# A change to a kernel

A Trainium2 kernel in raw Bass. Each change is traced through the code before it is run; then its result is given, and at the end why.

## The inputs

From the reference program:

~~~python
kernel_name = 'mk_gnn_resnorm_d4_gnn_r8_7e25ef'
~~~

The reference program's inputs, by name, type and shape:

~~~text
x: float32 [6250, 64]
src: int32 [206250]
dst: int32 [206250]
edge_attr_32: float32 [206250, 32]
edge_weight: float32 [206250]
edge_weight_n2: float32 [206250]
L0_gnn_W_low: float32 [64, 64]
L0_gnn_W_high: float32 [64, 64]
L0_gnn_W_mlp: float32 [64, 64]
L0_gnn_av_low: float32 [64, 1]
L0_gnn_av_high: float32 [64, 1]
L0_gnn_av_mlp: float32 [64, 1]
L0_gnn_att_vec: float32 [3, 3]
L1_gnn_u: float32 [16, 1]
L1_gnn_W1: float32 [97, 128]
L1_gnn_b1: float32 [128]
L1_gnn_W2: float32 [128, 64]
L1_gnn_b2: float32 [64]
L2_gnn_g: float32 [64, 256]
L2_gnn_mu: float32 [4, 2]
L2_gnn_sigma: float32 [4, 2]
L2_gnn_root: float32 [64, 64]
L2_gnn_bias: float32 [64]
L3_gnn_W1: float32 [64, 160]
L3_gnn_b1: float32 [64]
L3_gnn_W2: float32 [64, 64]
L3_gnn_b2: float32 [64]
L3_gnn_w_ih: float32 [192, 64]
L3_gnn_w_hh: float32 [192, 64]
L3_gnn_b_ih: float32 [192]
L3_gnn_b_hh: float32 [192]
~~~

## The kernel

This version passes the check below. Parts that the changes do not touch are left out, as marked.

~~~python
import concourse.bass as bass
from concourse import mybir
from contextlib import ExitStack
P = 128
CB = 32
BE = P * CB
SC = 9
SR = P * SC
NR = 4
SUB = 7
D = 64
F = 32
RW = F + 4
AT_DST, AT_LOW, AT_HIGH, AT_SRC = F, F + 1, F + 2, F + 3
HID = 128
W = 128
WS = 160
MW = 40
TB = 7
BIG = 3.0e38
EPS = 1e-5
# ... lines 22 to 26 left out
AX = mybir.AxisListType.X
# ... lines 28 to 32 left out
    tiles = -(-(n + 1) // P)
    tiles = -(-tiles // TB) * TB
    z = Names()
    z.n, z.e, z.NBK, z.EP = n, e, blocks, blocks * BE
    z.NT, z.NP, z.NB = tiles, tiles * P, tiles // TB
# ... lines 38 to 41 left out
    z.pairs = max(1, -(-(z.EP - 3 * 2048) // 4096))
# ... lines 43 to 46 left out
def at(g, size=1):
    return bass.ds(g * size, size)
def wait(eng, sem, value):
    if isinstance(value, int) and value <= 0:
        return
    eng.wait_ge(sem, value)
# ... lines 53 to 58 left out
def over_blocks(eng, blocks, body):
    if blocks > 1:
        with eng.Fori(0, blocks - 1) as b:
            body(b, True)
    body(blocks - 1, False)
def make(nc, ctx):
    def sb(name, shape, dt=fp32):
        return ctx.enter_context(nc.sbuf_tensor(name, shape, dt))
    def ps(name, shape, dt=fp32):
        return ctx.enter_context(nc.psum_tensor(name, shape, dt))
    def sem(name):
        return nc.alloc_semaphore(name)
    return sb, ps, sem
# ... lines 72 to 74 left out
        sb, ps, sem = make(nc, ctx)
# ... lines 76 to 98 left out
        ones_set = sem("ones_set")
# ... lines 100 to 114 left out
            def _(act):
                act.dma_start(src_g[:, :], a["src_rows"].rearrange("(g e) -> g e", g=NBK)).then_inc(rows_loaded, 16)
                act.dma_start(dst_i[:, :], a["dst_pc"]).then_inc(dst_loaded, 16)
                act.wait_ge(lo_ready, 1)
                act.dma_start(a["lo_d"], lo_b[:, :]).then_inc(lo_out, 16)
                act.wait_ge(lo_out, 16)
# ... lines 121 to 186 left out
    NT, NBK, HC = z.NT, z.NBK, CB // 2
    BK = 8
    with ExitStack() as ctx:
        sb, ps, sem = make(nc, ctx)
# ... lines 191 to 222 left out
        deg = ps("deg", [P, 512])[0:1, :]
# ... lines 224 to 525 left out
def grouping(nc, z, k, a):
    G = NR * z.NBK
    with ExitStack() as ctx:
        sb, ps, sem = make(nc, ctx)
# ... lines 530 to 535 left out
        first = ps("group_first", [P, 512])[:, 0:G]
# ... lines 537 to 540 left out
            def _(sp):
                for e, r in enumerate((0, SR - 1)):
                    sp.dma_start(ends[:, e, :, :], rows[:, :, r, AT_DST:AT_DST + 2]).then_inc(ends_in, 16)
            @block.tensor
            def _(pe):
                pe.wait_ge(ends_ready, 1)
                nc.tensor.matmul(first, k.ones[0:1, :], ends_f[:, 0, :], start=True, stop=True).then_inc(first_ready, 1)
# ... lines 548 to 604 left out
        sb, ps, sem = make(nc, ctx)
        row = [sb(f"r0_row{j}", [P, SC, RW]) for j in range(3)]
        xs = [sb(f"r0_x{j}", [P, SC, D]) for j in range(3)]
# ... lines 608 to 614 left out
        deg = sb("r0_deg", [1, z.NC])
        cols = [sb(f"r0_cols{j}", [1, MW], i32) for j in range(3)]
# ... lines 617 to 622 left out
        deg_turned, through = sem("r0_deg_turned"), sem("r0_through")
# ... lines 624 to 629 left out
        deg_in, free, val_ready, ones_set, deg_done, deg_out = (
            sem(n) for n in ("r0_deg_in", "r0_free", "r0_val_ready", "r0_ones_set", "r0_deg_done", "r0_deg_out"))
# ... lines 632 to 665 left out
            def _(act):
                count = n_windows(act, k)
                def body(n, m, b, j, r):
                    before = windows_before(act, z, k, m)
                    with act.Fori(0, count) as w:
                        act.wait_ge(onehot_ready[j], before + m + w + 1)
                        nc.scalar.activation(hot16[j][:, :], onehot[j][:, :, :].rearrange("p c w -> p (c w)"),
                                             ACT.Copy).then_inc(hot16_ready[j], 1)
                over_rounds(act, z, k, body)
# ... lines 675 to 746 left out
    mean = s[:, 0:TB]
    var = s[:, TB:2 * TB]
# ... lines 749 to 765 left out
def norm_scalar(nc, act, s, b, eps_in, eps_out):
    act.wait_ge(eps_in, b + 1)
    nc.scalar.activation(s[:, 2 * TB:3 * TB], s[:, TB:2 * TB], ACT.Sqrt).then_inc(eps_out, 1)
def layer0_nodes(nc, z, k, a):
    with ExitStack() as ctx:
        sb, ps, sem = make(nc, ctx)
# ... lines 772 to 777 left out
        xt = sb("xt", [D, TB * P])
        agg = sb("agg", [P, TB * P])
# ... lines 780 to 788 left out
        consts_in, x_in, staged, mm, relu, feats, sig, logit, expd, eps_in, eps_out, done = (
            sem(n) for n in ("consts_in", "x0_in", "staged", "branches_ready", "relu_ready", "feats_ready",
                             "sigmoid_ready", "logits_ready", "exp_ready", "var_ready", "std_ready", "x1_ready"))
        xt_in = sem("xt_in")
# ... lines 793 to 820 left out
                def stage(b):
                    sc.activation(agg[:, :], k.acc0[:, at(b, TB * P)], ACT.Copy).then_inc(staged, 1)
# ... lines 823 to 894 left out
        sb, ps, sem = make(nc, ctx)
# ... lines 896 to 905 left out
    NT = z.NT
    with ExitStack() as ctx:
        sb, ps, sem = make(nc, ctx)
        incl = sb("incl_t", [P, NT + 1])
        pairs = sb("pairs_f", [P, 1])
# ... lines 911 to 919 left out
            def _(pe):
                nc.tensor.matmul(below[:, :], k.after[:, :], k.cnt_sec[:, :], start=True, stop=True).then_inc(sums, 1)
                nc.tensor.matmul(total[:, :], k.ones[:, :], k.cnt_sec[:, :], start=True, stop=True).then_inc(sums, 1)
            @block.gpsimd
            def _(pool):
                pool.iota(steps_i[:, :], pattern=[[4096, z.pairs]], base=3 * 2048, channel_multiplier=0).then_inc(iotas, 1)
                pool.iota(trash_i[:, :], pattern=[[P, 3 * SC]], base=z.SR4, channel_multiplier=1).then_inc(iotas, 1)
# ... lines 927 to 958 left out
    NT = z.NT
    with ExitStack() as ctx:
        sb, ps, sem = make(nc, ctx)
# ... lines 962 to 966 left out
        lo = sb("s_lo", [P, SC])
        hi = sb("s_hi", [P, SC])
# ... lines 969 to 980 left out
        turned = ps("s_turned", [P, 2, 1024], bf16)
# ... lines 982 to 1044 left out
                def spread(n, j):
                    act.wait_ge(keys_ready, n + 1)
                    sc.activation(keys[:, :, :], key[j][:, :].unsqueeze(2).to_broadcast([P, SC, P]), ACT.Copy).then_inc(bc_in, 1)
                def copies(n):
                    act.wait_ge(turned_ready, n + 1)
                    sc.activation(lo_hot[:, 0:8 * P], turned[:, 0, :], ACT.Copy).then_inc(lo_hot_ready, 1)
                    sc.activation(lo_hot[:, 8 * P:SC * P], turned[:, 1, 0:(SC - 8) * P], ACT.Copy).then_inc(lo_hot_ready, 1)
# ... lines 1052 to 1061 left out
                def spread(n):
                    pe.wait_ge(bc_in, n + 1)
                    for c in range(SC):
                        last = mm(key_bc[:, c // 4, (c % 4) * P:(c % 4 + 1) * P], keys[:, c, :], k.ident[:, :], start=True, stop=True)
                    last.then_inc(bc_ready, 1)
# ... lines 1067 to 1151 left out
    S = TU * P
    with ExitStack() as ctx:
        sb, ps, sem = make(nc, ctx)
# ... lines 1155 to 1168 left out
        laid, key_laid, turned, keys_ready, same_ready, cut_ready, scanned, back_ready, st_ready, starts = (
            sem(n) for n in ("laid_out", "key_laid_out", "turned", "keys_ready", "same_ready", "cut_ready", "scanned", "back_ready", "st_ready", "store_starts"))
        with nc.Block() as block:
            @block.sync
            def _(sp):
                pairs = scan_pairs(sp, z, k)
                def step(j, b):
                    wait(sp, laid, j - 1)
                    wait(sp, key_laid, j - 1)
                    sp.sem_inc(starts, 1)
                    for q in range(4):
                        sp.dma_start(ld[b][:, q, :], quarter(a["sorted_d"], z, pairs, q, j)).then_inc(ld_in[b], 16)
                over_pairs(sp, pairs, step)
# ... lines 1182 to 1277 left out
def layer1_nodes(nc, z, k, a):
    Z = 3 * F + 2
    NB = z.NB
    with ExitStack() as ctx:
        sb, ps, sem = make(nc, ctx)
        ends = sb("ends", [P, z.NT, 2 * F])
        w1 = sb("l1_w1", [Z, HID])
        w2 = sb("l1_w2", [HID, D])
        b2 = sb("l1_b2", [P, D])
# ... lines 1287 to 1305 left out
        mean = part[:, 1, 0:TB]
        ends_in = [sem(f"ends_in{b}") for b in range(NB)]
        consts_in, edge_in, zb_ready, zt_ready, zt_copied, ht_ready, ht_copied, o_ready, o_read, eps_in, eps_out = (
            sem(n) for n in ("l1_consts", "edge_in", "zb_ready", "zt_ready", "zt_copied", "ht_ready", "ht_copied",
                             "o_ready", "o_read", "l1_var_ready", "l1_std_ready"))
        halves = ((0, 4), (4, TB))
        with nc.Block() as block:
# ... lines 1313 to 1324 left out
            def _(pool):
                for t in range(z.NT):
                    pool.indirect_dma_start(ends[:, t, :], None, a["scan_d"][:, :],
                                            bass.IndirectOffsetOnAxis(ap=k.end_i[:, t:t + 1], axis=0)).then_inc(ends_in[t // TB], 16)
            @block.vector
            def _(dve):
# ... lines 1331 to 1373 left out
                def features(b):
                    out, tiles = zb[b % 2], slice(b * TB, (b + 1) * TB)
# ... lines 1376 to 1389 left out
                def finish(b):
                    x = block_of(k, b)
                    var, std = s[:, 0:TB], s[:, TB:2 * TB]
# ... lines 1393 to 1417 left out
            def _(pe):
                def turn(b):
                    pe.wait_ge(zb_ready, b + 1)
                    for t in range(TB):
                        last = nc.tensor.transpose(zt_ps[:, t // 4, (t % 4) * P:(t % 4 + 1) * P], zb[b % 2][:, t, :], k.ident[:, :])
                    last.then_inc(zt_ready, 1)
# ... lines 1424 to 1439 left out
            def _(act):
# ... lines 1441 to 1445 left out
                def root(b):
                    act.wait_ge(eps_in, b + 1)
                    sc.activation(s[:, TB:2 * TB], s[:, 0:TB], ACT.Sqrt).then_inc(eps_out, 1)
# ... lines 1449 to 1456 left out
def block_of(k, b):
    return k.x[:, at(b, TB * D)].rearrange("p (t d) -> p t d", d=D)
def layer2(nc, z, k, a):
    with ExitStack() as ctx:
        sb, ps, sem = make(nc, ctx)
# ... lines 1462 to 1470 left out
def layer2_tables(nc, z, k, a):
    with ExitStack() as ctx:
        sb, ps, sem = make(nc, ctx)
# ... lines 1474 to 1476 left out
        root = sb("root_deg", [P, z.NT])
# ... lines 1478 to 1482 left out
        consts_in, deg_ready, root_ready, diff_ready, gain_ready, scaled_ready, starts = (
            sem(n) for n in ("l2_consts", "late_deg_ready", "root_ready", "diff_ready", "gain_ready", "scaled_ready", "l2_starts"))
        xg_ready, xg_out, part_ready, left_ready = (sem(n) for n in ("xg_ready", "xg_out", "part_ready", "left_ready"))
        with nc.Block() as block:
            @block.sync
            def _(sp):
                sp.dma_start(mu[:, :, :], a["L2_gnn_mu"].unsqueeze(0).to_broadcast([P, 4, 2])).then_inc(consts_in, 16)
                sp.dma_start(sigma[:, :, :], a["L2_gnn_sigma"].unsqueeze(0).to_broadcast([P, 4, 2])).then_inc(consts_in, 16)
                sp.wait_ge(xg_ready, 2)
                sp.dma_start(a["xg_d"].rearrange("(t p) w -> p t w", p=P), xg[:, :, :]).then_inc(xg_out, 16)
                sp.wait_ge(xg_out, 16)
            @block.gpsimd
            def _(pool):
                pool.tensor_copy(xg[:, :, 0:D], k.x[:, :].rearrange("p (t d) -> p t d", d=D)).then_inc(xg_ready, 1)
# ... lines 1497 to 1514 left out
            def _(dve):
# ... lines 1516 to 1543 left out
                def scale(b):
                    for kk in range(4):
                        v.tensor_tensor(scaled[b % 2][:, :, kk, :], block_of(k, b),
                                        gain[:, 0, b * TB:(b + 1) * TB, kk:kk + 1].to_broadcast([P, TB, D]),
                                        ALU.mult).then_inc(scaled_ready, 1)
                def rest(b, s, source):
# ... lines 1550 to 1560 left out
def layer2_edges(nc, z, k, a):
    NBK, NT = z.NBK, z.NT
    NS = NT // SUB
    with ExitStack() as ctx:
        sb, ps, sem = make(nc, ctx)
        row = [sb(f"g_row{j}", [P, SC, RW]) for j in range(3)]
        xs = [sb(f"g_x{j}", [P, SC, D + 4]) for j in range(3)]
# ... lines 1568 to 1573 left out
        cols = sb("g_cols", [1, MW], i32)
# ... lines 1575 to 1581 left out
        turned, copied = sem("g_drel_turned"), sem("g_drel_copied")
# ... lines 1583 to 1586 left out
        with nc.Block() as block:
# ... lines 1588 to 1662 left out
            def _(dve):
# ... lines 1664 to 1692 left out
                def body(n, m, b, j, r):
# ... lines 1694 to 1701 left out
                    with dve.Fori(0, count) as w:
                        col = dve.value_load(cols[0:1, bass.ds(w, 1)], min_val=0, max_val=z.NP)
# ... lines 1704 to 1712 left out
def layer2_nodes(nc, z, k, a):
    with ExitStack() as ctx:
        sb, ps, sem = make(nc, ctx)
# ... lines 1716 to 1718 left out
        agg = sb("l2_agg", [P, 2, TB * P])
        xs = sb("l2_xs", [P, TB * D])
        xt = sb("l2_xt", [D, TB * P])
# ... lines 1722 to 1724 left out
        xt_ps = ps("l2_xt_ps", [D, 2, 512])
        pb = ps("l2_pb", [P, 5, 512])
        consts_in, staged, turned, xt_ready, mm, products_read, eps_in, eps_out, done = (
            sem(n) for n in ("l2n_consts", "l2_staged", "l2_turned", "l2_xt_ready", "l2_products", "l2_products_read", "l2_var_ready",
                             "l2_std_ready", "x3_ready"))
        halves = ((0, 4), (4, TB))
        with nc.Block() as block:
            @block.sync
            def _(sp):
                gv = a["L2_gnn_g"].rearrange("i (h two d) -> two i h d", h=2, two=2)
                for two in range(2):
                    sp.dma_start(g_w[two * D:(two + 1) * D, :, :], gv[two]).then_inc(consts_in, 16)
                sp.dma_start(root_w[:, :], a["L2_gnn_root"]).then_inc(consts_in, 16)
                sp.dma_start(bias[:, :], a["L2_gnn_bias"].rearrange("(a h) -> a h", a=1).to_broadcast([P, D])).then_inc(consts_in, 16)
            @block.scalar
            def _(act):
                sc = nc.scalar
                def stage(b):
                    sc.activation(xs[:, :], k.x[:, at(b, TB * D)], ACT.Copy).then_inc(staged, 1)
                    sc.activation(agg[:, 0, :], k.acc0[:, at(b, TB * P)], ACT.Copy).then_inc(staged, 1)
                    sc.activation(agg[:, 1, :], k.acc1[:, at(b, TB * P)], ACT.Copy).then_inc(staged, 1)
                def block_(b, more):
                    act.wait_ge(turned, b + 1)
                    for h, (t0, t1_) in enumerate(halves):
                        sc.activation(xt[:, t0 * P:t1_ * P], xt_ps[:, h, 0:(t1_ - t0) * P], ACT.Copy).then_inc(xt_ready, 1)
                    if more:
                        stage(b + 1)
                    norm_scalar(nc, act, s, b, eps_in, eps_out)
                stage(0)
                over_blocks(act, z.NB, block_)
            @block.tensor
            def _(pe):
                pe.wait_ge(consts_in, 16 * 4)
                pe.sem_inc(products_read, 1)
                with pe.Fori(0, z.NB) as b:
                    pe.wait_ge(staged, b * 3 + 3)
                    pe.wait_ge(products_read, b + 1)
                    for i in range(TB):
                        col = slice(i * P, (i + 1) * P)
# ... lines 1764 to 1770 left out
                    last.then_inc(turned, 1)
                    pe.wait_ge(xt_ready, b * 2 + 2)
# ... lines 1773 to 1777 left out
            def _(dve):
                v = nc.vector
                dve.wait_ge(consts_in, 16 * 4)
                with dve.Fori(0, z.NB) as b:
# ... lines 1782 to 1794 left out
                    dve.drain()
                    v.tensor_tensor(y[:, :, :], y[:, :, :], bias[:, :].unsqueeze(1).to_broadcast([P, TB, D]), ALU.add)
                    dve.drain()
                    v.scalar_tensor_tensor(out=y[:, :, :], in0=y[:, :, :], scalar=0.0, in1=block_of(k, b), op0=ALU.max, op1=ALU.add)
# ... lines 1799 to 1827 stand in the diff
        halves = ((0, 4), (4, TB))
        with nc.Block() as block:
            @block.sync
            def _(sp):
# ... lines 1832 to 1843 stand in the diff
                    sp.wait_ge(parts_ready, b + 1)
# ... lines 1845 to 1859 stand in the diff
                    dve.wait_ge(pq_ready, 2 * (b + 1))
                    v.tensor_copy(part[:, :, 0, :], q)
                    dve.drain()
                    v.tensor_tensor(left[:, :, :], q, part[:, :, 0, :], ALU.subtract)
# ... lines 1864 to 1866 left out
                    v.tensor_tensor(left[:, :, :], left[:, :, :], part[:, :, 1, :], ALU.subtract)
                    dve.drain()
                    v.tensor_copy(part[:, :, 2, :], left[:, :, :]).then_inc(parts_ready, 1)
# ... lines 1870 to 1902 stand in the diff
    NS = NT // SUB
    SA = 4
    SB = SUB - SA
    LAG = 3
    RING = LAG + 1
    with ExitStack() as ctx:
        sb, ps, sem = make(nc, ctx)
# ... lines 1910 to 1921 left out
        parts = [sb(f"m_parts{u}", [P, SUB, 4 * D], bf16) for u in range(RING)]
# ... lines 1923 to 1929 left out
        cols = sb("m_cols", [1, MW], i32)
# ... lines 1931 to 1949 left out
        with nc.Block() as block:
            @block.sync
            def _(sp):
                sp.wait_ge(consts_set, 1)
                for c in range(SA):
                    sp.dma_start(w_four[c * F:(c + 1) * F, c * D:(c + 1) * D], a["L3_gnn_W1"][2 * D:2 * D + F, :]).then_inc(consts_in, 16)
# ... lines 1956 to 1998 left out
            def _(pe):
                mm, turn = nc.tensor.matmul, nc.tensor.transpose
# ... lines 2001 to 2006 left out
                def turn_in(n, j, u):
                    pe.wait_ge(copied, n * (2 * NS) + (2 * u + 3))
                    first, second = u * SUB * F, (u * SUB + SA) * F
# ... lines 2010 to 2086 left out
            def _(act):
                sc = nc.scalar
                def copies(n, u):
                    act.wait_ge(turned, n * NS + (u + 1))
                    act.wait_ge(pre_ready, n * NS + (u + NS))
                    sc.activation(ea_t[u % 2][:, 0:P], ea_ps[u % 2][:, 0:P], ACT.Copy).then_inc(copied, 1)
                    sc.activation(ea_t[u % 2][0:SB * F, P:2 * P], ea_ps[u % 2][0:SB * F, P:2 * P], ACT.Copy).then_inc(copied, 1)
# ... lines 2094 to 2106 left out
                def body(n, m, b, j, r):
                    copies(n, 0)
                    for u in range(NS):
# ... lines 2110 to 2117 left out
                        if u == 3:
                            act.wait_ge(turned_s, n + 1)
                            sc.activation(ea_s[:, 0:2 * P], pre_s[:, 0, 0:2 * P], ACT.Copy).then_inc(copied_s, 1)
                            sc.activation(ea_s[0:(SC - 8) * F, 2 * P:3 * P], pre_s[0:(SC - 8) * F, 0, 2 * P:3 * P], ACT.Copy).then_inc(copied_s, 1)
# ... lines 2122 to 2130 left out
            def _(dve):
# ... lines 2132 to 2148 left out
                def take_high(n, u):
                    dve.wait_ge(hi_ready, n * NS + (u + 1))
                    v.scalar_tensor_tensor(left[u % RING][:, :].rearrange("p (s d) -> p s d", d=D),
                                           hid[u % 3][:, :].rearrange("p (s d) -> p s d", d=D), 0.0,
                                           parts[u % RING][:, :, 0:D], ALU.max, ALU.subtract).then_inc(left_ready, 1)
                def take_middle(n, u):
                    dve.wait_ge(mid_ready, n * NS + (u + 1))
                    v.tensor_tensor(parts[u % RING][:, :, 2 * D:3 * D], left[u % RING][:, :].rearrange("p (s d) -> p s d", d=D),
                                    parts[u % RING][:, :, D:2 * D], ALU.subtract).then_inc(lo_ready, 1)
# ... lines 2158 to 2183 left out
                def body(n, m, b, j, r):
# ... lines 2185 to 2187 left out
                    for u in range(NS):
# ... lines 2189 to 2206 left out
                        if u == 4:
                            dve.drain()
                            dve.wait_ge(pre_s_ready, n + 2)
                            for h, part in ((0, slice(0, 8 * D)), (1, slice(8 * D, SC * D))):
# ... lines 2211 to 2216 left out
                    with dve.Fori(0, count) as w:
                        col = dve.value_load(cols[0:1, bass.ds(w, 1)], min_val=0, max_val=z.NP)
                        v.tensor_scalar(rel[:, :], rel[:, :], -float(WS), None, ALU.add)
                        dve.wait_ge(win_ready, before + w + 1)
                        v.tensor_tensor(k.acc0[0:D, bass.ds(col, WS)], win_s[:, :], k.acc0[0:D, bass.ds(col, WS)], ALU.add)
                        dve.drain()
                        expand()
                    dve.wait_ge(hid_used, n * NS + (2 * NS + 1))
                    v.tensor_tensor(k.acc0[:, bass.ds(base, W)], win[:, :], k.acc0[:, bass.ds(base, W)], ALU.add).then_inc(fast_ready, 1)
# ... lines 2226 to 2367 stand in the diff
        sb, ps, sem = make(nc, ctx)
        k = Names()
        k.x = sb("x_nodes", [P, z.NT * D])
        k.sq = sb("squares", [P, TB, D])
        k.acc0 = sb("acc0", [P, z.NC])
        k.ones = sb("ones", [P, P])
        k.ident = sb("ident", [P, P])
        k.before = sb("before", [P, P])
        k.after = sb("after", [P, P])
# ... lines 2377 to 2395 left out
        dram = lambda name, shape, dt=fp32: nc.dram_tensor(name, shape, dt).ap()
        a["span_d"] = dram("span_d", (z.NBK, 2))
        a["lo_d"] = dram("lo_d", (z.NBK, BE), bf16)
        a["pay_d"] = dram("pay_d", (z.grid_rows + z.sec_rows, RW))
        a["drel_d"] = dram("drel_d", (NR * z.NBK + 1, P, z.NT))
        a["drow_d"] = dram("drow_d", (NR * z.NBK, z.NT, P), bf16)
        a["deg_w_d"] = dram("deg_w_d", (z.NC,))
# ... lines 2403 to 2408 stand in the diff
        a["parts_d"] = dram("parts_d", (z.NC, 3 * D), bf16)
        with nc.cleanup_on_exit():
            with ExitStack() as early:
                sb, ps, sem = make(nc, early)
                k.total = sb("total", [P, z.NT * F])
                k.most = sb("most", [P, z.NT * F])
                with ExitStack() as edges:
                    sb, ps, sem = make(nc, edges)
                    k.lo, k.hi, k.cell, k.near = (sb(m, [P, z.NBK * CB]) for m in ("lo", "hi", "cell", "near"))
                    setup(nc, z, k, a)
                    placing(nc, z, k, a)
                grouping(nc, z, k, a)
                layer0_rest(nc, z, k, a)
# ... lines 2422 to 2430 stand in the diff
    import concourse.bacc as bacc
    from concourse import mybir as mb
    from concourse.bass_utils import run_bass_kernel_spmd as run
    n, e = inputs['x'].shape[0], inputs['src'].shape[0]
    z = sizes(n, e)
    def rows(array, count, fill):
        array = np.ascontiguousarray(array)
        padded = np.full((count,) + array.shape[1:], fill, array.dtype)
        padded[:array.shape[0]] = array
        return padded
    def packed(count, ea, dst, low, high, src):
        bits = np.zeros((count, RW), np.int32)
        bits[:, 0:F] = ea.view(np.int32)
        bits[:, AT_DST] = dst
# ... lines 2445 to 2451 left out
    src, dst = np.ascontiguousarray(inputs['src']), np.ascontiguousarray(inputs['dst'])
# ... lines 2453 to 2482 left out
~~~

## The check

Each version is built for the chip and then run in the instruction-level simulator with its race detector on. The run must end, and the outputs must be finite and agree with the reference within bounds. A version can fail by a data race, a semaphore race, a deadlock, NaN or inf, wrong values, a read of memory that it has not written, or a refusal by the build. The simulator fills memory that was never written with NaN and refuses most reads of bytes that still belong to an earlier tile. The race detector takes semaphore waits and drains, with what follows from them, as order. Queue order serves between TensorE's matmuls and transposes, except in the row-tile case below; on another engine it does not order a compute instruction's write after an earlier compute instruction's read, whatever the distance. It also counts as data races, when nothing orders them, two engines on one PSUM bank and 32-partition quadrant, reads included; two matmuls from different row tiles of one tiling mode into one bank and quadrant; and two Pool instructions in which different Q7 cores both read or both write the same 16 partitions, the cores being counted from each operand's start partition. A wait on an engine's compute instruction covers its earlier compute instructions. Most reads of SBUF or PSUM bytes last written under another tensor's name are refused, padding included.

## Change 1, to the kernel above

~~~diff
--- before.py
+++ after.py
@@ -1799,29 +1799,36 @@
                     dve.drain()
                     v.tensor_tensor(y[:, :, :], y[:, :, :], block_of(k, b), ALU.add)
                     norm_vector(nc, dve, k, y, s, b, eps_in, eps_out, done)
-def layer3(nc, z, k, a):
+def layer3(nc, z, k, a, out):
     with ExitStack() as ctx:
         sb, ps, sem = make(nc, ctx)
         k.pq = sb("pq", [P, z.NT, 2 * D])
+        k.wx = sb("l3_wx", [D + 3, 4 * D])
+        k.wc = sb("l3_wc", [P, 3 * D])
         layer3_tables(nc, z, k, a)
         layer3_edges(nc, z, k, a)
-        layer3_nodes(nc, z, k, a)
+        layer3_nodes(nc, z, k, a, out)
 def layer3_tables(nc, z, k, a):
     with ExitStack() as ctx:
         sb, ps, sem = make(nc, ctx)
         w = sb("l3_w_nodes", [D + 1, 2 * D])
-        xs = sb("l3_xs", [P, TB * D])
-        xt = sb("l3_xt", [D + 1, TB * P])
+        w2 = sb("l3_w2", [D, 2 * D])
+        w_ih = sb("l3_w_ih", [D, 3 * D])
+        b2 = sb("l3_b2", [D, D + 3])
+        xt = [sb(f"l3_xt{b}", [D + 2, TB * P]) for b in range(2)]
         zero = sb("l3_zero", [P, 3 * D], bf16)
         parts = [sb(f"parts{b}", [P, TB, 3, D], bf16) for b in range(2)]
         left = sb("left", [P, TB, D])
-        parts_ready = sem("parts_ready")
-        xt_ps = ps("l3_xt_ps", [D, 2, 512])
-        pq_ps = ps("pq_ps", [P, 2, 512])
-        consts_in, staged, turned, xt_ready, products, pq_ready, one_set, zero_out, pq_out = (
-            sem(n) for n in ("l3_consts", "l3_staged", "l3_turned", "l3_xt_ready", "l3_products", "pq_ready", "one_set",
-                             "zero_out", "pq_out"))
+        xt_ps = [ps(f"l3_xt_ps{b}", [D, 2, 512]) for b in range(2)]
+        pq_ps = [ps(f"pq_ps{b}", [P, 2, 512]) for b in range(2)]
+        w_ps = [pq_ps[1][:, 0, 0:3 * D], pq_ps[1][0:D + 3, 1, 0:3 * D]]
+        (consts_in, w_in, turned, xt_ready, products, pq_ready, rows_set, zero_set, zero_out, deg_out, pq_out, parts_ready,
+         w_mixed, wc_kept, wx_kept) = (
+            sem(n) for n in ("l3_consts", "l3_w_in", "l3_turned", "l3_xt_ready", "l3_products", "pq_ready", "l3_rows_set",
+                             "l3_zero_set", "zero_out", "l3_deg_out", "pq_out", "parts_ready", "l3_w_mixed", "l3_wc_kept",
+                             "l3_wx_kept"))
         parts_out = [sem(f"parts_out{b}") for b in range(2)]
+        xt_out = [sem(f"l3_xt_out{b}") for b in range(2)]
         pv = a["from_src_d"].rearrange("(b t p) d -> b p t d", p=P, t=TB)
         qv = a["from_dst_d"][0:z.NP, :].rearrange("(b t p) d -> b p t d", p=P, t=TB)
         rv = a["parts_d"][0:z.NP, :].rearrange("(b t p) d -> b p t d", p=P, t=TB)
@@ -1832,12 +1839,14 @@
                 sp.dma_start(w[0:D, 0:D], a["L3_gnn_W1"][0:D, :]).then_inc(consts_in, 16)
                 sp.dma_start(w[0:D, D:2 * D], a["L3_gnn_W1"][D:2 * D, :]).then_inc(consts_in, 16)
                 sp.dma_start(w[D:D + 1, 0:D], a["L3_gnn_b1"].rearrange("(a h) -> a h", a=1)).then_inc(consts_in, 16)
-                sp.wait_ge(one_set, 2)
+                sp.wait_ge(zero_set, 1)
                 sp.dma_start(a["parts_d"][z.NP:z.NP + P, :], zero[:, :]).then_inc(zero_out, 16)
                 sp.dma_start(a["parts_d"][z.NP + P:z.NC, :], zero[0:z.NC - z.NP - P, :]).then_inc(zero_out, 16)
                 sp.dma_start(a["from_dst_d"][z.NP:z.NP + P, :], zero[:, 0:2 * D].bitcast(fp32)).then_inc(zero_out, 16)
                 sp.dma_start(a["from_dst_d"][z.NP + P:z.NC, :], zero[0:z.NC - z.NP - P, 0:2 * D].bitcast(fp32)).then_inc(zero_out, 16)
                 for b in range(z.NB):
+                    sp.wait_ge(xt_ready, 2 * b + 2)
+                    sp.dma_start(a["xt_d"][0:D + 2, b * TB * P:(b + 1) * TB * P], xt[b % 2][:, :]).then_inc(xt_out[b % 2], 16)
                     sp.wait_ge(pq_ready, 2 * (b + 1))
                     sp.dma_start(pv[b], k.pq[:, b * TB:(b + 1) * TB, 0:D]).then_inc(pq_out, 16)
                     sp.dma_start(qv[b], k.pq[:, b * TB:(b + 1) * TB, D:2 * D]).then_inc(pq_out, 16)
@@ -1845,15 +1854,36 @@
                     sp.dma_start(rv[b], parts[b % 2][:, :, :, :].rearrange("p t s d -> p t (s d)")).then_inc(parts_out[b % 2], 16)
                 for b in range(2):
                     wait(sp, parts_out[b], (z.NB + 1 - b) // 2 * 16)
+                    wait(sp, xt_out[b], (z.NB + 1 - b) // 2 * 16)
                 sp.wait_ge(pq_out, 32 * z.NB)
                 sp.wait_ge(zero_out, 64)
+            @block.gpsimd
+            def _(pool):
+                pool.wait_ge(rows_set, 3)
+                pool.dma_start(a["xt_d"][D + 2:D + 3, :], a["deg_d"].rearrange("(a n) -> a n", a=1)).then_inc(deg_out, 16)
+                pool.dma_start(w2[:, 0:D], a["L3_gnn_W2"]).then_inc(w_in, 16)
+                pool.dma_start(w2[:, D:2 * D], a["L3_gnn_W2"]).then_inc(w_in, 16)
+                pool.dma_start(w_ih[:, :], a["L3_gnn_w_ih"]).then_inc(w_in, 16)
+                pool.dma_start(b2[:, D + 2:D + 3], a["L3_gnn_b2"].rearrange("(h a) -> h a", a=1)).then_inc(w_in, 16)
+                pool.dma_start(k.wx[0:D, 0:2 * D], a["L3_gnn_w_hh"][:, 0:2 * D]).then_inc(w_in, 16)
+                pool.dma_start(k.wx[0:D, 3 * D:4 * D], a["L3_gnn_w_hh"][:, 2 * D:3 * D]).then_inc(w_in, 16)
+                b_hh = a["L3_gnn_b_hh"].rearrange("(a h) -> a h", a=1)
+                pool.dma_start(k.wx[D:D + 1, 0:2 * D], b_hh[:, 0:2 * D]).then_inc(w_in, 16)
+                pool.dma_start(k.wx[D:D + 1, 3 * D:4 * D], b_hh[:, 2 * D:3 * D]).then_inc(w_in, 16)
+                pool.dma_start(k.wx[D + 1:D + 2, 0:3 * D], a["L3_gnn_b_ih"].rearrange("(a h) -> a h", a=1)).then_inc(w_in, 16)
+                pool.wait_ge(deg_out, 16)
             @block.vector
             def _(dve):
                 v = nc.vector
-                v.memset(zero[:, :], 0.0).then_inc(one_set, 1)
-                v.memset(xt[D:D + 1, :], 1.0).then_inc(one_set, 1)
-                v.memset(w[D:D + 1, D:2 * D], 0.0).then_inc(one_set, 1)
-                v.memset(k.acc0[:, :], 0.0).then_inc(one_set, 1)
+                v.memset(zero[:, :], 0.0).then_inc(zero_set, 1)
+                v.memset(w[D:D + 1, D:2 * D], 0.0).then_inc(rows_set, 1)
+                v.memset(b2[:, 0:D + 2], 0.0).then_inc(rows_set, 1)
+                v.memset(k.wx[:, :], 0.0).then_inc(rows_set, 1)
+                v.memset(xt[0][D:D + 2, :], 1.0).then_inc(rows_set, 1)
+                v.memset(xt[1][D:D + 2, :], 1.0).then_inc(rows_set, 1)
+                v.memset(k.acc0[:, :], 0.0)
+                dve.wait_ge(w_mixed, 2)
+                v.tensor_tensor(k.wx[:, 0:3 * D], k.wx[:, 0:3 * D], w_ps[1], ALU.add).then_inc(wx_kept, 1)
                 for b in range(z.NB):
                     part, q = parts[b % 2], k.pq[:, b * TB:(b + 1) * TB, D:2 * D]
                     wait(dve, parts_out[b % 2], b // 2 * 16)
@@ -1870,33 +1900,49 @@
             @block.scalar
             def _(act):
                 sc = nc.scalar
+                def copies(b):
+                    act.wait_ge(turned, b + 1)
+                    wait(act, xt_out[b % 2], b // 2 * 16)
+                    wait(act, products, b - 1)
+                    for h, (t0, t1_) in enumerate(halves):
+                        sc.activation(xt[b % 2][0:D, t0 * P:t1_ * P], xt_ps[b % 2][:, h, 0:(t1_ - t0) * P],
+                                      ACT.Copy).then_inc(xt_ready, 1)
+                copies(0)
+                act.wait_ge(w_mixed, 2)
+                sc.activation(k.wc[:, :], w_ps[0], ACT.Copy).then_inc(wc_kept, 1)
                 for b in range(z.NB):
-                    wait(act, turned, b)
-                    sc.activation(xs[:, :], k.x[:, b * TB * D:(b + 1) * TB * D], ACT.Copy).then_inc(staged, 1)
-                    act.wait_ge(turned, b + 1)
-                    wait(act, products, b)
-                    for h, (t0, t1_) in enumerate(halves):
-                        sc.activation(xt[0:D, t0 * P:t1_ * P], xt_ps[:, h, 0:(t1_ - t0) * P], ACT.Copy).then_inc(xt_ready, 1)
+                    if b + 1 < z.NB:
+                        copies(b + 1)
                     act.wait_ge(products, b + 1)
                     for h, (t0, t1_) in enumerate(halves):
                         sc.activation(k.pq[:, b * TB + t0:b * TB + t1_, :],
-                                      pq_ps[:, h, 0:(t1_ - t0) * P].rearrange("p (t d) -> p t d", d=P), ACT.Copy).then_inc(pq_ready, 1)
+                                      pq_ps[b % 2][:, h, 0:(t1_ - t0) * P].rearrange("p (t d) -> p t d", d=P), ACT.Copy).then_inc(pq_ready, 1)
             @block.tensor
             def _(pe):
-                pe.wait_ge(consts_in, 16 * 3)
-                pe.wait_ge(one_set, 3)
-                for b in range(z.NB):
-                    pe.wait_ge(staged, b + 1)
-                    wait(pe, xt_ready, 2 * b)
+                def turn(b):
+                    wait(pe, xt_ready, 2 * (b - 1))
                     for i in range(TB):
-                        last = nc.tensor.transpose(xt_ps[:, i // 4, (i % 4) * P:(i % 4 + 1) * P], xs[:, i * D:(i + 1) * D],
+                        t = b * TB + i
+                        last = nc.tensor.transpose(xt_ps[b % 2][:, i // 4, (i % 4) * P:(i % 4 + 1) * P], k.x[:, t * D:(t + 1) * D],
                                                    k.ident[:, :])
                     last.then_inc(turned, 1)
+                turn(0)
+                pe.wait_ge(w_in, 16 * 9)
+                pe.wait_ge(rows_set, 5)
+                nc.tensor.matmul(w_ps[0], w2[:, :], w_ih[:, :], start=True, stop=True).then_inc(w_mixed, 1)
+                nc.tensor.matmul(w_ps[1], b2[:, :], w_ih[:, :], start=True, stop=True).then_inc(w_mixed, 1)
+                pe.wait_ge(consts_in, 16 * 3)
+                for b in range(z.NB):
+                    if b + 1 < z.NB:
+                        turn(b + 1)
                     pe.wait_ge(xt_ready, 2 * b + 2)
-                    wait(pe, pq_ready, 2 * b)
+                    if b == 1:
+                        pe.wait_ge(wc_kept, 1)
+                        pe.wait_ge(wx_kept, 1)
+                    wait(pe, pq_ready, 2 * (b - 1))
                     for i in range(TB):
-                        last = nc.tensor.matmul(pq_ps[:, i // 4, (i % 4) * P:(i % 4 + 1) * P], xt[:, i * P:(i + 1) * P], w[:, :],
-                                                start=True, stop=True)
+                        last = nc.tensor.matmul(pq_ps[b % 2][:, i // 4, (i % 4) * P:(i % 4 + 1) * P],
+                                                xt[b % 2][0:D + 1, i * P:(i + 1) * P], w[:, :], start=True, stop=True)
                     last.then_inc(products, 1)
 def layer3_edges(nc, z, k, a):
     NBK, NT = z.NBK, z.NT
@@ -2226,142 +2272,133 @@
                     dve.sem_inc(free, 1)
                 over_rounds(dve, z, k, body)
                 dve.drain()
-def layer3_nodes(nc, z, k, a):
-    GT = 4 * D
+def layer3_nodes(nc, z, k, a, out):
+    full, rest = z.n // P, z.n % P
+    early = z.NB - 2
     with ExitStack() as ctx:
         sb, ps, sem = make(nc, ctx)
-        w2 = sb("l3_w2", [P, D])
-        b2 = sb("l3_b2", [1, D])
-        deg = sb("l3_deg", [1, z.NP])
-        dg = sb("l3_dg", [1, TB * P])
-        w_ih = sb("l3_w_ih", [D + 1, 3 * D])
-        w_hh = sb("l3_w_hh", [D + 1, 3 * D])
-        xs = sb("n_xs", [P, TB * D])
-        xt = sb("n_xt", [D + 1, TB * P])
-        hs = sb("n_hs", [P, TB * P])
-        agg = sb("n_agg", [D + 1, TB * P])
-        rz = sb("n_rz", [P, TB, 2 * D])
-        nn = sb("n_n", [P, TB, D])
+        xt = sb("n_xt", [D + 3, z.NP])
+        rz = [sb(f"n_rz{b}", [P, TB, 2 * D]) for b in range(2)]
+        nn = [sb(f"n_n{b}", [P, TB, D]) for b in range(2)]
+        sq = [sb(f"n_sq{b}", [P, TB, D]) for b in range(2)]
         y = sb("y3", [P, TB, D])
-        s = sb("s3", [P, 3 * TB])
-        xt_ps = ps("n_xt_ps", [D, 2, 512])
-        agg_ps = ps("n_agg_ps", [D, 2, 512])
-        gates = ps("gates", [P, 4, 512])
-        (consts_in, ones_set, staged, turned, copied, summed, gates_ready, rz_ready, n_ready, n_done, eps_in, eps_out, done) = (
-            sem(n) for n in ("n_consts", "n_ones", "n_staged", "n_turned", "n_copied", "n_summed", "gates_ready", "rz_ready",
-                             "n_ready", "n_done", "n_var_ready", "n_std_ready", "x4_ready"))
+        mean = sb("n_mean", [P, TB])
+        var = sb("n_var", [P, z.NT])
+        std = sb("n_std", [P, z.NT])
+        gates = [ps(f"gates{h}", [P, 4, 4 * D]) for h in range(2)]
+        xt_in = [sem(f"n_xt_in{b}") for b in range(z.NB)]
+        gates_ready, rz_ready, n_ready, n_done, y_ready, sq_ready, var_ready, std_ready, done, out_done = (
+            sem(n) for n in ("gates_ready", "rz_ready", "n_ready", "n_done", "n_y_ready", "n_sq_ready", "n_var_ready",
+                             "n_std_ready", "x4_ready", "out_done"))
         halves = ((0, 4), (4, TB))
+        parts = ((0, early * TB), (early * TB, z.NT))
+        def nodes_of(b):
+            return k.x[:, b * TB * D:(b + 1) * TB * D].rearrange("p (t d) -> p t d", d=D)
         with nc.Block() as block:
             @block.sync
             def _(sp):
-                sp.dma_start(w2[0:D, :], a["L3_gnn_W2"]).then_inc(consts_in, 16)
-                sp.dma_start(w2[D:2 * D, :], a["L3_gnn_W2"]).then_inc(consts_in, 16)
-                sp.dma_start(deg[:, :], a["deg_d"].rearrange("(a n) -> a n", a=1)).then_inc(consts_in, 16)
-                sp.dma_start(w_ih[0:D, :], a["L3_gnn_w_ih"]).then_inc(consts_in, 16)
-                sp.dma_start(w_hh[0:D, :], a["L3_gnn_w_hh"]).then_inc(consts_in, 16)
-                sp.dma_start(b2[:, :], a["L3_gnn_b2"].rearrange("(a h) -> a h", a=1)).then_inc(consts_in, 16)
-                sp.dma_start(w_ih[D:D + 1, :], a["L3_gnn_b_ih"].rearrange("(a h) -> a h", a=1)).then_inc(consts_in, 16)
-                sp.dma_start(w_hh[D:D + 1, :], a["L3_gnn_b_hh"].rearrange("(a h) -> a h", a=1)).then_inc(consts_in, 16)
-            def gate(i, lo, hi):
-                o = (i % 2) * GT
-                return gates[:, i // 2, o + lo:o + hi]
-            def pairs(lo, hi):
-                six = gates[:, 0:3, :].rearrange("p a (b n) -> p a b n", b=2)[:, :, :, lo:hi]
-                return ((six, slice(0, 6)), (gates[:, 3, lo:hi], slice(6, 7)))
+                for b in range(z.NB):
+                    cols = slice(b * TB * P, (b + 1) * TB * P)
+                    sp.dma_start(xt[:, cols], a["xt_d"][:, cols]).then_inc(xt_in[b], 16)
+                begun = 0
+                for b in range(z.NB):
+                    sp.wait_ge(done, b + 1)
+                    t0, t1_ = b * TB, min((b + 1) * TB, full)
+                    if t1_ > t0:
+                        sp.dma_start(out[t0 * P:t1_ * P, :].rearrange("(t p) d -> p t d", p=P),
+                                     k.x[:, t0 * D:t1_ * D].rearrange("p (t d) -> p t d", d=D)).then_inc(out_done, 16)
+                        begun += 1
+                    if rest and t0 <= full < t0 + TB:
+                        sp.dma_start(out[full * P:z.n, :], k.x[0:rest, full * D:(full + 1) * D]).then_inc(out_done, 16)
+                        begun += 1
+                sp.wait_ge(out_done, 16 * begun)
+            @block.tensor
+            def _(pe):
+                for b in range(z.NB):
+                    pe.wait_ge(xt_in[b], 16)
+                    for h, (t0, t1_) in enumerate(halves):
+                        wait(pe, n_ready, 2 * (b - 1) + h + 1)
+                        for i in range(t0, t1_):
+                            col = slice((b * TB + i) * P, (b * TB + i + 1) * P)
+                            nc.tensor.matmul(gates[h][:, i - t0, :], xt[:, col], k.wx[:, :], start=True, stop=False)
+                            last = nc.tensor.matmul(gates[h][:, i - t0, 0:3 * D], k.acc0[:, col], k.wc[:, :], start=False, stop=True)
+                        last.then_inc(gates_ready, 1)
             @block.scalar
             def _(act):
                 sc = nc.scalar
-                def stage(b):
-                    sc.activation(xs[:, :], k.x[:, at(b, TB * D)], ACT.Copy).then_inc(staged, 1)
-                    sc.activation(hs[:, :], k.acc0[:, at(b, TB * P)], ACT.Copy).then_inc(staged, 1)
-                    sc.activation(dg[:, :], deg[:, at(b, TB * P)], ACT.Copy).then_inc(staged, 1)
-                def copies(b):
-                    act.wait_ge(turned, b + 1)
+                def square(b):
+                    act.wait_ge(y_ready, b + 1)
+                    sc.activation(sq[b % 2][:, :, :], nodes_of(b), ACT.Square).then_inc(sq_ready, 1)
+                def root(i):
+                    lo, hi = parts[i]
+                    act.wait_ge(var_ready, i + 1)
+                    sc.activation(std[:, lo:hi], var[:, lo:hi], ACT.Sqrt).then_inc(std_ready, 1)
+                for b in range(z.NB):
+                    wait(act, y_ready, b - 1)
                     for h, (t0, t1_) in enumerate(halves):
-                        sc.activation(xt[0:D, t0 * P:t1_ * P], xt_ps[:, h, 0:(t1_ - t0) * P], ACT.Copy).then_inc(copied, 1)
-                        sc.activation(agg[0:D, t0 * P:t1_ * P], agg_ps[:, h, 0:(t1_ - t0) * P], ACT.Copy).then_inc(copied, 1)
-                def block_(b, more):
-                    if more:
-                        stage(b + 1)
-                    act.wait_ge(gates_ready, b + 1)
-                    for src, tiles in pairs(0, 2 * D):
-                        if tiles.start:
-                            dst = rz[:, 6, :]
-                        else:
-                            dst = rz[:, 0:6, :].rearrange("p (a b) n -> p a b n", b=2)
-                        sc.activation(dst, src, ACT.Sigmoid).then_inc(rz_ready, 1)
-                    act.wait_ge(n_ready, b + 2)
-                    sc.activation(nn[:, :, :], nn[:, :, :], ACT.Tanh).then_inc(n_done, 1)
-                    if more:
-                        copies(b + 1)
-                    norm_scalar(nc, act, s, b, eps_in, eps_out)
-                act.wait_ge(consts_in, 16 * 8)
-                stage(0)
-                copies(0)
-                over_blocks(act, z.NB, block_)
-            @block.tensor
-            def _(pe):
-                pe.wait_ge(consts_in, 16 * 8)
-                pe.wait_ge(ones_set, 2)
-                pe.sem_inc(n_ready, 1)
-                with pe.Fori(0, z.NB) as b:
-                    pe.wait_ge(staged, b * 3 + 3)
-                    pe.sem_inc(summed, 1)
-                    for h, (t0, t1_) in enumerate(halves):
-                        nc.tensor.matmul(agg_ps[:, h, 0:(t1_ - t0) * P], w2[:, :], hs[:, t0 * P:t1_ * P], start=True, stop=False)
-                        nc.tensor.matmul(agg_ps[:, h, 0:(t1_ - t0) * P], b2[:, :], dg[:, t0 * P:t1_ * P], start=False, stop=True)
-                    for i in range(TB):
-                        last = nc.tensor.transpose(xt_ps[:, i // 4, (i % 4) * P:(i % 4 + 1) * P], xs[:, i * D:(i + 1) * D],
-                                                   k.ident[:, :])
-                    last.then_inc(turned, 1)
-                    pe.wait_ge(copied, b * 4 + 4)
-                    pe.wait_ge(n_ready, b + 1)
-                    for i in range(TB):
-                        col = slice(i * P, (i + 1) * P)
-                        nc.tensor.matmul(gate(i, 0, 2 * D), agg[:, col], w_ih[:, 0:2 * D], start=True, stop=False)
-                        nc.tensor.matmul(gate(i, 0, 2 * D), xt[:, col], w_hh[:, 0:2 * D], start=False, stop=True)
-                        nc.tensor.matmul(gate(i, 2 * D, 3 * D), agg[:, col], w_ih[:, 2 * D:3 * D], start=True, stop=True)
-                        last = nc.tensor.matmul(gate(i, 3 * D, 4 * D), xt[:, col], w_hh[:, 2 * D:3 * D], start=True, stop=True)
-                    last.then_inc(gates_ready, 1)
-                pe.wait_ge(summed, z.NB)
+                        act.wait_ge(gates_ready, 2 * b + h + 1)
+                        sc.activation(rz[b % 2][:, t0:t1_, :], gates[h][:, 0:t1_ - t0, 0:2 * D], ACT.Sigmoid).then_inc(rz_ready, 1)
+                    act.wait_ge(n_ready, 2 * b + 2)
+                    sc.activation(nn[b % 2][:, :, :], nn[b % 2][:, :, :], ACT.Tanh).then_inc(n_done, 1)
+                    if b:
+                        square(b - 1)
+                root(0)
+                square(z.NB - 1)
+                root(1)
             @block.vector
             def _(dve):
                 v = nc.vector
-                v.memset(xt[D:D + 1, :], 1.0).then_inc(ones_set, 1)
-                v.memset(agg[D:D + 1, :], 1.0).then_inc(ones_set, 1)
-                def tiles_of(x, tiles):
-                    return x[:, 6, :] if tiles.start else x[:, 0:6, :].rearrange("p (a b) n -> p a b n", b=2)
-                with dve.Fori(0, z.NB) as b:
-                    dve.drain()
-                    dve.wait_ge(rz_ready, b * 2 + 2)
-                    for src, tiles in pairs(3 * D, 4 * D):
-                        v.tensor_tensor(tiles_of(nn, tiles), src, tiles_of(rz[:, :, 0:D], tiles), ALU.mult)
-                    dve.drain()
-                    for (src, tiles), inc in zip(pairs(2 * D, 3 * D), (0, 1)):
-                        last = v.tensor_tensor(tiles_of(nn, tiles), src, tiles_of(nn, tiles), ALU.add)
-                    dve.drain().then_inc(n_ready, 1)
+                def candidates(b):
+                    for h, (t0, t1_) in enumerate(halves):
+                        dve.wait_ge(rz_ready, 2 * b + h + 1)
+                        n = nn[b % 2][:, t0:t1_, :]
+                        v.tensor_tensor(n, gates[h][:, 0:t1_ - t0, 3 * D:4 * D], rz[b % 2][:, t0:t1_, 0:D], ALU.mult)
+                        dve.drain()
+                        v.tensor_tensor(n, gates[h][:, 0:t1_ - t0, 2 * D:3 * D], n, ALU.add).then_inc(n_ready, 1)
+                def mix(b):
+                    x, n = nodes_of(b), nn[b % 2][:, :, :]
                     dve.wait_ge(n_done, b + 1)
-                    v.tensor_tensor(y[:, :, :], block_of(k, b), nn[:, :, :], ALU.subtract)
-                    dve.drain()
-                    v.tensor_tensor(y[:, :, :], y[:, :, :], rz[:, :, D:2 * D], ALU.mult)
-                    dve.drain()
-                    v.tensor_tensor(y[:, :, :], y[:, :, :], nn[:, :, :], ALU.add)
-                    dve.drain()
-                    v.tensor_tensor(y[:, :, :], y[:, :, :], block_of(k, b), ALU.add)
-                    norm_vector(nc, dve, k, y, s, b, eps_in, eps_out, done)
-def write_out(nc, z, k, out):
-    with ExitStack() as ctx:
-        sb, ps, sem = make(nc, ctx)
-        out_done = sem("out_done")
-        full, rest = z.n // P, z.n % P
-        with nc.Block() as block:
-            @block.sync
-            def _(sp):
-                sp.dma_start(out[0:full * P, :].rearrange("(t p) d -> p t d", p=P),
-                             k.x[:, 0:full * D].rearrange("p (t d) -> p t d", d=D)).then_inc(out_done, 16)
-                if rest:
-                    sp.dma_start(out[full * P:z.n, :], k.x[0:rest, full * D:(full + 1) * D]).then_inc(out_done, 16)
-                sp.wait_ge(out_done, 16 + 16 * (rest > 0))
+                    v.tensor_tensor(y[:, :, :], x, n, ALU.subtract)
+                    v.tensor_tensor(x, x, n, ALU.add)
+                    dve.drain()
+                    v.tensor_tensor(y[:, :, :], y[:, :, :], rz[b % 2][:, :, D:2 * D], ALU.mult)
+                    dve.drain()
+                    v.tensor_tensor(x, x, y[:, :, :], ALU.add)
+                    dve.drain()
+                    v.tensor_reduce(mean[:, :], x, AX, ALU.add)
+                    dve.drain()
+                    v.scalar_tensor_tensor(out=x, in0=mean[:, :].unsqueeze(2).to_broadcast([P, TB, D]), scalar=-1.0 / D, in1=x,
+                                           op0=ALU.mult, op1=ALU.add).then_inc(y_ready, 1)
+                def spread(b):
+                    dve.wait_ge(sq_ready, b + 1)
+                    v.tensor_reduce(var[:, b * TB:(b + 1) * TB], sq[b % 2][:, :, :], AX, ALU.add)
+                def variances(i):
+                    lo, hi = parts[i]
+                    dve.drain()
+                    v.tensor_scalar(var[:, lo:hi], var[:, lo:hi], 1.0 / D, EPS, ALU.mult, ALU.add).then_inc(var_ready, 1)
+                def scale(i, first, last):
+                    lo, hi = parts[i]
+                    dve.wait_ge(std_ready, i + 1)
+                    v.reciprocal(std[:, lo:hi], std[:, lo:hi])
+                    dve.drain()
+                    for b in range(first, last):
+                        x = nodes_of(b)
+                        v.tensor_tensor(x, x, std[:, b * TB:(b + 1) * TB].unsqueeze(2).to_broadcast([P, TB, D]),
+                                        ALU.mult).then_inc(done, 1)
+                for b in range(z.NB):
+                    candidates(b)
+                    if b > 0:
+                        mix(b - 1)
+                    if b > 1:
+                        spread(b - 2)
+                variances(0)
+                mix(z.NB - 1)
+                spread(z.NB - 2)
+                spread(z.NB - 1)
+                variances(1)
+                scale(0, 0, early)
+                scale(1, early, z.NB)
+                dve.drain()
 def build(nc, n, e, a, out, stop=None):
     z = sizes(n, e)
     with ExitStack() as ctx:
@@ -2403,6 +2440,7 @@
         a["sorted_d"] = dram("sorted_d", (z.SR4 + 3 * SR, RW))
         a["scan_d"] = dram("scan_d", (z.scan_rows, 2 * F))
         a["deg_d"] = dram("deg_d", (z.NP,))
+        a["xt_d"] = dram("xt_d", (D + 3, z.NP))
         a["xg_d"] = dram("xg_d", (z.NP, D + 4))
         a["from_src_d"] = dram("from_src_d", (z.NP, D))
         a["from_dst_d"] = dram("from_dst_d", (z.NC, D))
@@ -2422,9 +2460,8 @@
                 layer0_nodes(nc, z, k, a)
                 layer1(nc, z, k, a)
         layer2(nc, z, k, a)
-        layer3(nc, z, k, a)
-        write_out(nc, z, k, out)
-_TRANSPOSED = ('L3_gnn_W1', 'L3_gnn_W2', 'L3_gnn_w_ih', 'L3_gnn_w_hh')
+        layer3(nc, z, k, a, out)
+_TRANSPOSED = ('L3_gnn_W1', 'L3_gnn_w_ih', 'L3_gnn_w_hh')
 _DATA = ['x', 'src', 'dst', 'edge_attr_32', 'edge_weight', 'edge_weight_n2']
 def kernel(**inputs):
     import numpy as np
~~~

### Trace

1. The hunks in order.
   - `layer3`: takes `out`; adds `k.wx` [67, 256] and `k.wc` [128, 192], which live across the three phases.
   - `layer3_tables` names: `xs` is gone, `xt` and the PSUM tensors become pairs, and `w2`, `w_ih`, `b2` and the semaphores `w_in`, `rows_set`, `zero_set`, `xt_out` and others are added.
   - sync: waits `zero_set` where it waited `one_set` 2, and stores `xt[b % 2][:, :]` to `xt_d`.
   - gpsimd: new weight loads.
   - vector: reordered memsets, plus an add into `k.wx`.
   - scalar and tensor: software pipelining, plus two weight products.
   - `layer3_nodes`: rewritten; `write_out` is merged into it.
   - `build` and host: `xt_d` added; `L3_gnn_W2` is no longer transposed.

2. PSUM space in `layer3_tables`. Each `[.., 2, 512]` fp32 tensor is 4 KiB per partition, which is two banks, and four of them make eight. That fits the eight banks of the Trainium skill's PSUM page. `w_ps[0]` is bank 0 of `pq_ps[1]`, and `w_ps[1]` is its bank 1 on 67 partitions.

3. Is the borrowed `pq_ps[1]` overwritten too early? Scalar reads `w_ps[0]` and vector reads `w_ps[1]`, in different banks, both after `w_mixed` 2. The first product into `pq_ps[1]` is at b = 1, behind `pe.wait_ge(wc_kept, 1)` and `pe.wait_ge(wx_kept, 1)`. That closes it.

4. Weight loads. Pool waits `rows_set` 3, which follows the memsets of `w`, `b2` and `k.wx`, so no load is later cleared by a memset. The `w_in` increments number two for `w2`, one for `w_ih`, one for `b2`, two for `w_hh`, two for `b_hh` and one for `b_ih`: nine, equal to `16 * 9`. Vector's add into `k.wx` waits `w_mixed` 2, and PE issued those products after `w_in` 144, so the loads precede the add.

5. Values of the folded weights. `w2` is the stationary operand, so `w_ps[0]`[m, n] is the sum over k of W2[k, m] w_ih[k, n]. With W2 no longer transposed, k is its output index, which is the index `w_ih` needs as input. The two copies of W2 cover both 64-row halves of `acc0`. In `b2`, columns 0 to 65 are zero and column 66 is the bias, so row 66 of `k.wx` gets b2·w_ih, to be multiplied by degree. Rows 64 and 65 carry `b_hh` and `b_ih` and meet rows of ones. Arithmetic agrees.

6. Reuse of `xt`. `copies(b)` waits `turned` b + 1, `xt_out[b % 2]` at b // 2 * 16 and `products` at b - 1. For b = 2 that is `turned` 3, one store of buffer 0 complete, and product 0 complete. The data rows of a reused buffer are safe.

7. The first store of `xt[0]`: who orders its rows 64 and 65? They are written only by `v.memset(xt[0][D:D + 2, :], 1.0).then_inc(rows_set, 1)`, the fourth `rows_set` increment and the fifth memset in vector's list. The reader is `sp.dma_start(a["xt_d"][0:D + 2, ...], xt[b % 2][:, :])`, which reads all 66 rows. Sync's waits ahead of it at b = 0 are `sp.wait_ge(zero_set, 1)` and `sp.wait_ge(xt_ready, 2)`.

8. Following those two waits. `zero_set` comes from vector's first memset, so it covers nothing issued afterwards. `xt_ready` 2 comes from scalar's `copies(0)`, which waits `turned` 1 and skips its two other waits (values 0 and -1). `turned` 1 comes from `turn(0)`; its wait is `2 * (0 - 1)`, skipped, and it reads only `k.x` and `k.ident`. The line `pe.wait_ge(rows_set, 5)` stands after `turn(0)`, so it does not reach `turned` 1. No printed path leads from the memset of `xt[0]` rows 64 and 65 to that DMA. The removed code had no such store; its ones row was read by PE alone, after `one_set` 3.

9. Does b = 1 have the same hole? `turn(1)` is issued after PE's `rows_set` 5 wait, so `turned` 2, then `xt_ready` 4, then the store of `xt[1]` all follow both memsets. Only the first block is exposed. PE's product of block 0 also follows `rows_set` 5.

10. Could timing hide it? Vector's memset and the chain of PE, scalar and sync run on independent sequencers. The Trainium skill's architecture page says engines synchronize only through semaphores. A late DMA would read right data in one run, yet the race detector counts order and not luck. If the DMA came early, it would read the rows before the ones are there.

11. `layer3_nodes`, PE and scalar. At block b, half h, PE waits `n_ready` 2(b - 1) + h + 1: for b = 1, h = 0 that is 1, after block 0's first half was consumed by vector, which itself waited for scalar's sigmoid. The halves are separate two-bank tensors. Two 256-column groups share a bank, but each closes before the next `start=True`. `rz[b % 2]` is rewritten after `y_ready` b - 1, that is, after `mix(b - 2)`. These hold.

12. `mix` on vector. `v.tensor_tensor(y[:, :, :], x, n, ALU.subtract)` reads `x`; the next instruction, `v.tensor_tensor(x, x, n, ALU.add)`, writes `x`, and neither a wait nor a drain stands between them. The check says queue order on an engine other than TensorE does not order a write after an earlier read. This is a second unordered pair, on every block, reached later in the kernel.

13. The rest of `mix` has a drain before each dependent read. `spread` waits `sq_ready`, and `variances` and `scale` have drains or `std_ready`. Output stores wait `done`, and sync waits `16 * begun`. No cyclic wait shows up: `copies(1)` needs `turned` 2, which PE issues before it needs `wc_kept`.

14. Weighing. No deadlock or wrong formula was found. The unordered read of `xt[0][64:66]` by the first `xt_d` store holds whatever the timing and is met first; the write of `x` after a read in `mix` is of the same class. The forecast is a data race.

Verdict before the run: it fails with a data race (chance of passing: 4 in 100).

### Result

The version failed with a data race.

~~~text
RaceCondition: Single-core race (core 0)
READ(l3_xt0) without proper synchronization with prior op WRITE(l3_xt0) which is DVE instruction #6349, but this READ is only synchronized with DVE instructions through #6345. The current op is SDMA packets on HWDGE queue of SP (qSPDynamicHW) engines 0,1,2,3,4,5,6,7,8,9,10 (#848 on engine 0).
Prior Instruction I-14567 : DVE Memset out=[dt.float32@l3_xt0_set+57344:[[896, 2], [1, 896]]] mode=Const constant=1065353216  update:S[l3_rows_set]++1
Current Instruction I-14493 :  SP DMACopy wait:S[l3_xt_ready]>=2 out=[dt.float32@xt_d_set:[[6272, 66], [1, 896]]] in=[dt.float32@l3_xt0_set:[[896, 66], [1, 896]]] queue=qSPDynamicHW mode=Copy oob_is_err=True cce_op=AluOpType.bypass single_packet=False ant_dge_precooked=True  update:S[l3_xt_out0]+=16
  F
~~~

## Trying a fix

Steps 7 and 8 found this: DVE #6349 is the rows memset of `l3_xt0`, read by SP's store behind `l3_xt_ready` 2, which reaches only #6345. SP needs `rows_set` 5 before its stores; `turn(0)` stays free. Step 12's pair in `mix` gets a drain.

~~~diff
--- before.py
+++ after.py
@@ -1845,4 +1845,5 @@
                 sp.dma_start(a["from_dst_d"][z.NP:z.NP + P, :], zero[:, 0:2 * D].bitcast(fp32)).then_inc(zero_out, 16)
                 sp.dma_start(a["from_dst_d"][z.NP + P:z.NC, :], zero[0:z.NC - z.NP - P, 0:2 * D].bitcast(fp32)).then_inc(zero_out, 16)
+                sp.wait_ge(rows_set, 5)
                 for b in range(z.NB):
                     sp.wait_ge(xt_ready, 2 * b + 2)
@@ -2360,4 +2361,5 @@
                     dve.wait_ge(n_done, b + 1)
                     v.tensor_tensor(y[:, :, :], x, n, ALU.subtract)
+                    dve.drain()
                     v.tensor_tensor(x, x, n, ALU.add)
                     dve.drain()
~~~

The five `rows_set` increments come from memsets that vector issues without any wait, so sync's new wait always ends and puts both ones-row memsets before every `xt_d` store that sync issues. The drain orders the read of `x` before its write. Neither line adds space or changes a count. What remains is a fault hidden behind the first, in a left-out line or in the rewritten node phase; the printed waits there recount cleanly, so a pass is likely. Chance of passing: 86 in 100.

The patched version passed the check.

The run confirms the patched version whole; it was not run on a chip. `sp.wait_ge(rows_set, 5)` cures the fault and keeps `turn(0)` free. No message names the pair in `mix`. The drain there follows the check's stated rule that queue order on vector does not order a write after an earlier read. It is not `l3_xt_ready` 2 "which reaches only #6345": that is `zero_set` 1. Count 5 also makes the first store wait for the memset of `xt[1]`, which that store does not read.

## Why change 1 failed

The deciding rule comes from the Trainium skill's architecture page: engines run in parallel and synchronize only through semaphores. Before the change the ones row stayed on chip and only PE read it, behind `pe.wait_ge(one_set, 3)`. The new DMA made SP a second reader without such a wait.

A chip could therefore store rows without the ones whenever vector is late, and those rows multiply the gate biases in rows 64 and 65 of `k.wx`.

The trace in hindsight. Steps 7 and 8 decided it: they traced both of SP's waits back and found that neither reached the memset. Step 9, that block 1 is not exposed, holds by the code; the added wait covers both buffers, so the run does not test it.

Step 12 follows from the check's stated rule. The message names only `l3_xt0`, and the patched version put a drain between the two lines of `mix`, so no printed run shows "a second unordered pair, on every block" to be a fault. It rests on the check's stated rule alone, as does "is of the same class" in step 14.

The pass also settles, for the checker, the borrowed `pq_ps[1]`, the weight folding and the absence of a wait cycle.

To carry over. When a DMA newly stores a whole tile whose rows come from two engines, trace each row range's writer to a wait of the issuing engine. A wait that another engine makes later in its stream, here PE's `rows_set` 5 after `turn(0)`, does not cover signals it sent earlier.
